# A change to a kernel

A Trainium2 kernel in raw Bass. Each change is traced through the code before it is run; then its result is given, and at the end why.

## The reference

~~~python
import numpy as np
import jax
import jax.numpy as jnp
def _softmax(x, axis=-1):
    return jax.nn.softmax(x, axis=axis)
def _gelu(x):
    return jax.nn.gelu(x, approximate=True)
def _silu(x):
    return jax.nn.silu(x)
def _sigmoid(x):
    return jax.nn.sigmoid(x)
def _layernorm(x, axis=-1, eps=1e-05):
    m = jnp.mean(x, axis=axis, keepdims=True)
    v = jnp.var(x, axis=axis, keepdims=True)
    return (x - m) / jnp.sqrt(v + eps)
def _scatter_add(tgt, idx, src, axis=0):
    return tgt.at[idx].add(src)
def _segment_sum(src, seg, n):
    return jax.ops.segment_sum(src, seg, n)
kernel_name = 'mk_adj_resnorm_d1_adj_r2_442dab'
def setup_inputs(seed: int=0):
    np.random.seed(seed)
    _w = jnp.asarray
    def _rec_inputs():
        import jax
        import jax.numpy as jnp
        _gk = jax.random.key(seed)
        x = -9.806e-05 + 1 * jax.random.normal(jax.random.fold_in(_gk, 1), (4096, 128), jnp.float32)
        _a = jax.random.bernoulli(jax.random.fold_in(_gk, 2), 0.000976562, (4096, 4096))
        _a = jnp.logical_or(_a, jnp.swapaxes(_a, -1, -2))
        _a = jnp.logical_or(_a, jnp.eye(4096, dtype=bool))
        adj = _a.astype(jnp.int32)
        return (x, adj)
    x, adj = _rec_inputs()
    def _L0_gnn_setup():
        import jax, jax.numpy as jnp
        import numpy as np
        NEG_INF = -9000000000000000.0
        LEAKY_SLOPE = 0.2
        key = jax.random.key(seed)
        k1, k2, k3, k4 = jax.random.split(key, 4)
        N, dim = (2048, 128)
        hidden = jax.random.normal(k1, (N, dim), dtype=jnp.float32)
        adj = jax.random.randint(k2, (N, N), 0, 5)
        W = jax.random.normal(k3, (4, dim), dtype=jnp.float32) * (1.0 / np.sqrt(dim))
        b = jax.random.normal(k4, (4,), dtype=jnp.float32) * 0.01
        return {'hidden': hidden, 'adj': adj, 'W': W, 'b': b}
    _L0_gnn_all = _L0_gnn_setup()
    _L0_gnn_in = {k: v for k, v in _L0_gnn_all.items() if k in ('W', 'b')}
    del _L0_gnn_all
    return {'x': x, 'adj': adj, 'L0_gnn_W': _L0_gnn_in['W'], 'L0_gnn_b': _L0_gnn_in['b']}
def reference(x, adj, L0_gnn_W, L0_gnn_b):
    import jax
    import jax.numpy as jnp
    def _L0_gnn_ref(hidden, adj, W, b):
        import jax, jax.numpy as jnp
        import numpy as np
        NEG_INF = -9000000000000000.0
        LEAKY_SLOPE = 0.2
        hw = hidden[None, :, :] * W[:, None, :]
        e = jnp.einsum('knd,md->knm', hw, hidden) + b[:, None, None]
        e = jax.nn.leaky_relu(e, negative_slope=LEAKY_SLOPE)
        neg = jnp.asarray(NEG_INF, dtype=e.dtype)
        alpha = jnp.where(adj == 1, e[0], neg)
        alpha = jnp.where(adj == 2, e[1], alpha)
        alpha = jnp.where(adj == 3, e[2], alpha)
        alpha = jnp.where(adj == 4, e[3], alpha)
        alpha = jax.nn.softmax(alpha, axis=-1)
        return alpha @ hidden
    x = _layernorm(x + _L0_gnn_ref(x, adj, L0_gnn_W, L0_gnn_b), axis=-1)
    return x
_drawn_inputs = setup_inputs
def setup_inputs(seed=0):
    import zlib
    import numpy as np
    out = dict(_drawn_inputs(seed))
    spreads = {}
    factors = {'L0_gnn_b': 50.318}
    for name, (base, spread) in spreads.items():
        noise = np.random.default_rng([zlib.crc32(name.encode()), seed]).standard_normal(out[name].shape)
        drawn = base * np.exp(spread * noise) if base else spread * noise
        out[name] = jnp.asarray(drawn.astype(out[name].dtype))
    for name, factor in factors.items():
        out[name] = (out[name] * factor).astype(out[name].dtype)
    return out
~~~

## The kernel

This version passes the check below. Parts that the changes do not touch are left out, as marked.

~~~python
import concourse.bass as bass
from concourse import mybir
from contextlib import ExitStack
P = 128
BANK = 512
SLOPE = 0.2
EPS = 1e-5
NEG = -9000000000000000.0
BIG = 2.0 ** 63
X_SCALE = 16.0
XW_SCALE = 64.0
PROB_SCALE = 4096.0
SCORE_SCALE = X_SCALE * XW_SCALE
PAD = 2.0 ** -20
TINY_SUM = 1e-30
FLAG_SCORE = 1e15
FLAG_PART = 32768.0
UNITS = 8
def graph_attention(nc, x_d, adj_d, w_d, b_d, out_d):
    f32, f16, bf16, i32 = mybir.dt.float32, mybir.dt.float16, mybir.dt.bfloat16, mybir.dt.int32
    ALU, ACT, AX = mybir.AluOpType, mybir.ActivationFunctionType, mybir.AxisListType
    N, D = x_d.shape
    HEADS = w_d.shape[0]
    TILES = N // P
    PAIRS = TILES // 2
    HALF = 2 * BANK
    QUARTERS = N // HALF
    BLOCKS = BANK // P
# ... lines 29 to 33 left out
    with ctx:
        def sb(name, shape, dt):
            return ctx.enter_context(nc.sbuf_tensor(name, shape, dt))
        def ps(name, shape, dt):
            return ctx.enter_context(nc.psum_tensor(name, shape, dt))
        def sem(name):
            return ctx.enter_context(nc.semaphore(name))
        x = sb("x", [P, TILES, D], f32)
        xparts = sb("xparts", [P, TILES, 2 * D], f16)
        xT_hi = sb("xT_hi", [P, N], f16)
        xT_lo = sb("xT_lo", [P, N], f16)
        xwT_hi = sb("xwT_hi", [P, N], f16)
        xwT_lo = sb("xwT_lo", [P, N], f16)
# ... lines 47 to 55 left out
        b_all = sb("b_all", [P, HEADS], f32)
        w_scaled = sb("w_scaled", [P, 1], f32)
        relu_bias = sb("relu_bias", [P, 1], f32)
        chunk_max = sb("chunk_max", [P, 2, QUARTERS], f32)
# ... lines 60 to 66 left out
        scaled_sum = sb("scaled_sum", [P, 2, QUARTERS], f32)
        row_sum = sb("row_sum", [P, 2], f32)
        inv_sum = sb("inv_sum", [P, 2], f32)
        y_hi = sb("y_hi", [P, 2, D], f32)
        y = sb("y", [P, 2, D], f32)
        stats = sb("stats", [P, 2, 6], f32)
        mean_var = sb("mean_var", [P, 2, 2], f32)
        var_eps = sb("var_eps", [P, 2], f32)
        rstd = sb("rstd", [P, 2], f32)
        warm = sb("warm", [P, 1], f32)
        minus_half = sb("minus_half", [P, 1], f32)
        normed = sb("normed", [P, 2, D], f32)
        flag_parts = sb("flag_parts", [P, 2 * QUARTERS + 1], f32)
        flag_scaled = sb("flag_scaled", [P, 2 * QUARTERS + 1], f32)
        flag_row = sb("flag_row", [P, 1], f32)
        flag_max = sb("flag_max", [P, 1], f32)
        flag_word = sb("flag_word", [P, 1], i32)
        score_ps = ps("score_ps", [P, 2, HALF], f32)
        work_ps = ps("work_ps", [P, 4, BANK], f32)
        trans_ps = work_ps[:, 0:3, :]
        mixed_ps = work_ps[:, 3, :]
        x_loaded = [sem(f"x_loaded{c}") for c in range(QUARTERS)]
        w_loaded = sem("w_loaded")
        b_loaded = sem("b_loaded")
        cleared = sem("cleared")
        ident_ready = sem("ident_ready")
        xparts_hi = sem("xparts_hi")
        xparts_ready = sem("xparts_ready")
        xT_ready = sem("xT_ready")
        xT_hi_ready = sem("xT_hi_ready")
        xT_split = sem("xT_split")
        adj_begun = sem("adj_begun")
        bias_ready = sem("bias_ready")
        passed = sem("passed")
        adj_loaded = [sem(f"adj_loaded{s}") for s in range(2)]
        mask_ready = sem("mask_ready")
        mask_last_ready = sem("mask_last_ready")
        scores_ready = sem("scores_ready")
        masked_ready = sem("masked_ready")
        relu_ready = sem("relu_ready")
        leaky_ready = sem("leaky_ready")
        max_kept = sem("max_kept")
        max_part_ready = sem("max_part_ready")
        max_pad_ready = sem("max_pad_ready")
# ... lines 111 to 149 left out
        def back(r, lag):
            return (r - lag) // UNITS, (r - lag) % UNITS
        def exists(tile):
            return not isinstance(tile, int) or 0 <= tile < TILES
        def first(tile, n=1):
            return isinstance(tile, int) and tile < n
        def over_pairs(eng, pair, peeled, drained=2):
            for j in range(peeled):
                pair(j)
            with eng.Fori(peeled, PAIRS) as j:
                pair(j)
            for j in range(PAIRS, PAIRS + drained):
                pair(j)
        def set_up_ps(c):
            return score_ps[:, c, :] if c < 2 else \
                work_ps[:, 2 * c - 4:2 * c - 2, :].rearrange("p a b -> p (a b)")
        def settled(eng):
            eng.sem_inc(passed, 1)
        OWN_MASKS = QUARTERS - 1
        T_LAG = 12
        HI_LAG = T_LAG
        LO_LAG = T_LAG + 1
        MIX_LAG = T_LAG + 2
        EXP_LAG = 10
        @block.sync
        def _(sp):
            n = TILES // QUARTERS
            for c in range(QUARTERS):
                sp.dma_start(x[:, n * c:n * c + n, :], x_rows[:, n * c:n * c + n, :]).then_inc(x_loaded[c], 16)
                if c == 1:
                    sp.dma_start(adj[:, 0, 0:N // 2], adj_tiles[:, 0, 0:N // 2]).then_inc(adj_begun, 16)
            sp.dma_start(adj[:, 0, N // 2:N], adj_tiles[:, 0, N // 2:N]).then_inc(adj_loaded[0], 16)
            sp.dma_start(adj[:, 1, :], adj_tiles[:, 1, :]).then_inc(adj_loaded[1], 16)
            STORE_LAG = 5
            def pair(j):
                for s in range(2):
                    i = 2 * j + s
                    if exists(i) and not first(i, 2):
                        sp.wait_ge(mask_ready, OWN_MASKS * (i - 1))
                        sp.wait_ge(mask_last_ready, i - 1)
                        sp.dma_start(adj[:, s, :], adj_tiles[:, bass.ds(i, 1), :]).then_inc(adj_loaded[s], 16)
                    k = i - STORE_LAG
                    if exists(k):
                        store(k, 1 - s)
            def store(k, s):
                sp.wait_ge(norm_ready, k + 1)
                sp.dma_start(out_tiles[:, bass.ds(k, 1), :], normed[:, s, :]).then_inc(stored[s], 16)
            over_pairs(sp, pair, peeled=3, drained=3)
            for s in range(2):
                sp.wait_ge(stored[s], 16 * PAIRS)
            sp.wait_ge(flag_ready, 1)
            general = sp.value_load(flag_word[0:1, 0:1], min_val=0, max_val=1)
            with sp.If(general > 0):
                with sp.Fori(0, TILES) as t:
                    sp.dma_start(adj[:, 0, :], adj_tiles[:, bass.ds(t, 1), :]).then_inc(g_adj, 16)
                    sp.wait_ge(g_norm, t + 1)
                    sp.dma_start(out_tiles[:, bass.ds(t, 1), :], normed[:, 0, :]).then_inc(g_stored, 16)
                sp.wait_ge(g_stored, 16 * TILES)
            sp.nop()
        @block.gpsimd
        def _(pool):
# ... lines 211 to 213 left out
            nc.gpsimd.affine_select(out=ident[:, :], in_=ident[:, :], compare_op=ALU.not_equal, fill=1.0, base=0,
                                    pattern=[[-1, P]], channel_multiplier=1).then_inc(ident_ready, 1)
            def make_mask(i, s):
                pool.wait_ge(adj_loaded[s], 8 * (i - s) + 16)
                if not first(i, 2):
                    pool.wait_ge(masked_ready, QUARTERS * i - QUARTERS)
                settled(pool)
                nc.gpsimd.tensor_scalar(mask_last[:, s, :], adj[:, s, N - HALF:N], -1.0, BIG,
                                        ALU.add, ALU.mult).then_inc(mask_last_ready, 1)
            def leaky(i, s, c):
                q = QUARTERS * i + c
                part = probs[:, s, HALF * c:HALF * c + HALF]
                pool.wait_ge(relu_ready, q + 1)
                nc.gpsimd.tensor_tensor(part, part, relu[:, c % 2, :], ALU.add).then_inc(leaky_ready, 1)
            def layer_norm(i, s):
                pool.wait_ge(var_ready, i + 1)
# ... lines 230 to 239 left out
                nc.gpsimd.tensor_scalar(normed[:, s, :], y[:, s, :], mean_var[:, s, 0:1], rstd[:, s:s + 1],
                                        ALU.subtract, ALU.mult).then_inc(norm_ready, 1)
            make_mask(0, 0)
            def pair(j):
                for s in range(2):
                    i = 2 * j + s
                    for c in range(QUARTERS):
                        if exists(i):
                            leaky(i, s, c)
                        if exists(i) and c == QUARTERS - 1:
                            nc.gpsimd.tensor_copy(row_max[:, bass.ds(i, 1)],
                                                  chunk_max[:, s, QUARTERS - 1:QUARTERS]).then_inc(max_kept, 1)
                        if c == 1 and exists(i - 3):
                            layer_norm(i - 3, 1 - s)
                        if c == 1 and exists(i + 1):
                            make_mask(i + 1, 1 - s)
# ... lines 256 to 262 left out
            nc.gpsimd.partition_all_reduce(flag_max[:, :], flag_row[:, :], P,
                                           bass.bass_isa.ReduceOp.max).then_inc(flag_step_pool, 1)
            pool.wait_ge(flag_step_pool, 1)
            nc.gpsimd.tensor_scalar(flag_word[:, :], flag_max[:, :], 1.0, None, ALU.is_gt).then_inc(flag_ready, 1)
# ... lines 267 to 269 left out
            with pool.If(general > 0):
                for s in range(2):
                    pool.wait_ge(stored[s], 16 * PAIRS)
                with pool.Fori(0, TILES) as t:
                    pool.wait_ge(g_var, t + 1)
                    settled(pool)
                    nc.gpsimd.tensor_scalar(var_eps[:, 0:1], mean_var[:, 0, 1:2], EPS, None,
                                            ALU.add).then_inc(g_pool, 1)
                    pool.wait_ge(g_pool, 2 * t + 1)
                    nc.gpsimd.tensor_tensor(rstd[:, 0:1], var_eps[:, 0:1], minus_half[:, :],
                                            ALU.pow).then_inc(g_pool, 1)
                    pool.wait_ge(g_pool, 2 * t + 2)
                    settled(pool)
                    nc.gpsimd.tensor_scalar(normed[:, 0, :], y[:, 0, :], mean_var[:, 0, 0:1], rstd[:, 0:1],
                                            ALU.subtract, ALU.mult).then_inc(g_norm, 1)
                    pool.wait_ge(g_stored, 16 * t + 16)
            pool.nop()
        @block.tensor
        def _(pe):
            pe.wait_ge(ident_ready, 1)
            for c in range(QUARTERS):
                pe.wait_ge(x_loaded[c], 16)
                for k in range(HALF // P):
                    last = nc.tensor.transpose(set_up_ps(c)[:, P * k:P * k + P], x[:, HALF // P * c + k, :],
                                               ident[:, :])
                last.then_inc(xT_ready, 1)
            def scores(j, r):
                off, u = back(r, 0)
                i = 2 * j + off
                if not exists(i):
                    return
                c, h = u // 2, u % 2
                if isinstance(j, int) and j == 0 and off == 0 and h == 0:
                    pe.wait_ge(xT_split, c + 1)
                if h == 0 and not (isinstance(i, int) and QUARTERS * i + c < 2):
                    pe.wait_ge(masked_ready, QUARTERS * i + c - 1)
                out = score_ps[:, c % 2, h * BANK:h * BANK + BANK]
                cols = slice(u * BANK, u * BANK + BANK)
                rows = bass.ds(P * i, P)
                nc.tensor.matmul(out, xwT_hi[:, rows], xT_hi[:, cols], start=True, stop=False)
                nc.tensor.matmul(out, xwT_hi[:, rows], xT_lo[:, cols], start=False, stop=False)
                nc.tensor.matmul(out, xwT_lo[:, rows], xT_hi[:, cols], start=False, stop=True)\
                    .then_inc(scores_ready, 1)
            def transposes(j, r):
                off, g = back(r, T_LAG)
                i = 2 * j + off
                if not exists(i):
                    return
                if g % 2 == 0:
                    pe.wait_ge(probs_ready, QUARTERS * i + g // 2 + 1)
                if g >= 3 or not first(i):
                    pe.wait_ge(low_ready, UNITS * i + g - (2 if g >= 3 else 4 if g == 2 else 1))
                for k in range(BLOCKS):
                    m = g * BANK + k * P
                    last = nc.tensor.transpose(trans_ps[:, g % 3, P * k:P * k + P], probs[:, off % 2, m:m + P],
                                               ident[:, :])
                last.then_inc(transposed, 1)
            def mix(j, r):
                off, g = back(r, MIX_LAG)
                i = 2 * j + off
                if not exists(i) or g == 0:
                    return
                if g == 1:
                    if first(i):
                        pe.wait_ge(xparts_ready, QUARTERS)
                    else:
                        pe.wait_ge(y_ready, i)
                    mix_unit(i, 0)
                mix_unit(i, g)
            def mix_unit(i, g):
                pe.wait_ge(low_ready, UNITS * i + g + 1)
                for k in range(BLOCKS):
                    m = g * BLOCKS + k
                    hi = probT_hi[:, g % 4, P * k:P * k + P]
                    lo = probT_lo[:, g % 4, P * k:P * k + P]
                    nc.tensor.matmul(mixed_ps[:, 0:2 * D], hi, xparts[:, m, :], start=(m == 0), stop=False,
                                     skip_group_check=True)
                    last = nc.tensor.matmul(mixed_ps[:, 0:D], lo, xparts[:, m, 0:D], start=False,
                                            stop=(m == TILES - 1), skip_group_check=True)
                last.then_inc(mixed, 1)
            def pair(j):
                for r in range(2 * UNITS):
                    scores(j, r)
                    transposes(j, r)
                    mix(j, r)
            over_pairs(pe, pair, peeled=2)
            pe.wait_ge(flag_ready, 1)
            general = pe.value_load(flag_word[0:1, 0:1], min_val=0, max_val=1)
            with pe.If(general > 0):
                for c in range(QUARTERS):
                    if c >= 2:
                        pe.wait_ge(g_xT, c - 1)
                    for k in range(HALF // P):
                        last = nc.tensor.transpose(score_ps[:, c % 2, P * k:P * k + P],
                                                   x[:, HALF // P * c + k, :], ident[:, :])
                    last.then_inc(g_transposed, 1)
                pe.wait_ge(g_xT, QUARTERS)
                with pe.Fori(0, TILES) as t:
                    pe.wait_ge(g_xw, t + 1)
                    for n in range(HEADS * UNITS):
                        u, k = n // HEADS, n % HEADS
                        if n >= 2:
                            pe.wait_ge(g_read, HEADS * UNITS * t + n - 1)
                        nc.tensor.matmul(score_ps[:, n % 2, 0:BANK], relu[:, 0, P * k:P * k + P],
                                         probs[:, 1, u * BANK:u * BANK + BANK], start=True, stop=True)\
                            .then_inc(g_scores, 1)
                    pe.wait_ge(g_probs, t + 1)
                    for g in range(UNITS):
                        for k in range(BLOCKS):
# ... lines 379 to 381 left out
                        last.then_inc(g_probT, 1)
                        pe.wait_ge(g_copied, UNITS * t + g + 1)
                        for k in range(BLOCKS):
                            m = g * BLOCKS + k
                            last = nc.tensor.matmul(mixed_ps[:, 0:D], relu[:, 1, P * k:P * k + P],
                                                    x[:, m, :], start=(m == 0), stop=(m == TILES - 1))
                        last.then_inc(g_mixed, 1)
            pe.nop()
        @block.scalar
        def _(act):
            act.dma_start(w_col[:, :], w_d.rearrange("k d -> d k"), allow_slow_non_contiguous=True).then_inc(w_loaded, 16)
            act.dma_start(b_all[:, :], b_d.rearrange("(a k) -> a k", a=1).broadcast_to([P, HEADS]))\
                .then_inc(b_loaded, 16)
            act.wait_ge(cleared, 2)
            nc.scalar.activation(warm[:, :], minus_half[:, :], ACT.Exp)
            for c in range(QUARTERS):
                cols = slice(HALF * c, HALF * c + HALF)
                act.wait_ge(xT_ready, c + 1)
                nc.scalar.activation(xT_hi[:, cols], set_up_ps(c), ACT.Copy, scale=X_SCALE).then_inc(xT_hi_ready, 1)
                if c == 0:
                    act.wait_ge(bias_ready, 2)
                nc.scalar.activation(xwT_hi[:, cols], set_up_ps(c), ACT.Copy, scale=w_scaled[:, :])\
                    .then_inc(xT_hi_ready, 1)
            for c in range(QUARTERS):
                rows = slice(TILES // QUARTERS * c, TILES // QUARTERS * (c + 1))
                act.wait_ge(x_loaded[c], 16)
                nc.scalar.activation(xparts[:, rows, 0:D], x[:, rows, :], ACT.Copy, scale=X_SCALE)\
                    .then_inc(xparts_hi, 1)
            def do_relu(j, r):
                off, u = back(r, 3)
                i = 2 * j + off
                if u % 2 or not exists(i):
                    return
                q = QUARTERS * i + u // 2
                c = u // 2
                act.wait_ge(masked_ready, q + 1)
                if not (isinstance(q, int) and q < 2):
                    act.wait_ge(leaky_ready, q - 1)
                nc.scalar.activation(relu[:, c % 2, :], probs[:, off % 2, HALF * c:HALF * c + HALF], ACT.Relu,
                                     bias=relu_bias[:, :], scale=1.0 / SLOPE - 1.0).then_inc(relu_ready, 1)
            def do_exp(j, r):
                off, u = back(r, EXP_LAG)
                i = 2 * j + off
                if u % 2 or not exists(i):
                    return
                s, c = off % 2, u // 2
                if c == 0:
                    act.wait_ge(shift_ready, i + 1)
                    if not first(i, 2):
                        act.wait_ge(sum_ready, i - 1)
                act.wait_ge(leaky_ready, QUARTERS * i + c + 1)
                part = probs[:, s, HALF * c:HALF * c + HALF]
                nc.scalar.activation(part, part, ACT.Exp, bias=shift[:, s:s + 1], scale=SLOPE / SCORE_SCALE,
                                     accum_out=part_sum[:, s, c:c + 1]).then_inc(probs_ready, 1)
            def do_high(j, r):
                off, g = back(r, HI_LAG)
                i = 2 * j + off
                if not exists(i):
                    return
                act.wait_ge(transposed, UNITS * i + g + 1)
                if not (isinstance(i, int) and UNITS * i + g < 4):
                    act.wait_ge(mixed, UNITS * i + g - 3)
                nc.scalar.activation(probT_hi[:, g % 4, :], trans_ps[:, g % 3, :], ACT.Copy,
                                     scale=PROB_SCALE).then_inc(high_ready, 1)
            def pair(j):
                for r in range(2 * UNITS):
                    do_high(j, r)
                    do_relu(j, r)
                    do_exp(j, r)
            over_pairs(act, pair, peeled=2)
            act.wait_ge(flag_ready, 1)
            general = act.value_load(flag_word[0:1, 0:1], min_val=0, max_val=1)
            with act.If(general > 0):
                for c in range(QUARTERS):
                    act.wait_ge(g_transposed, c + 1)
                    nc.scalar.activation(probs[:, 1, HALF * c:HALF * c + HALF], score_ps[:, c % 2, :],
                                         ACT.Copy).then_inc(g_xT, 1)
                with act.Fori(0, TILES) as t:
                    act.wait_ge(g_alpha, t + 1)
                    nc.scalar.activation(probs[:, 0, :], probs[:, 0, :], ACT.Exp, bias=shift[:, 0:1],
                                         accum_out=part_sum[:, 0, 0:1]).then_inc(g_probs, 1)
                    for g in range(UNITS):
                        act.wait_ge(g_probT, UNITS * t + g + 1)
                        if g:
                            act.wait_ge(g_mixed, UNITS * t + g)
                        nc.scalar.activation(relu[:, 1, 0:BANK], trans_ps[:, 0, :], ACT.Copy).then_inc(g_copied, 1)
            act.nop()
        @block.vector
        def _(dve):
            dve.wait_ge(w_loaded, 16)
            nc.vector.tensor_scalar(w_scaled[:, :], w_col[:, 0:1], XW_SCALE, None, ALU.mult).then_inc(bias_ready, 1)
            dve.wait_ge(b_loaded, 16)
            nc.vector.tensor_scalar(relu_bias[:, :], b_all[:, 0:1], (1.0 / SLOPE - 1.0) * SCORE_SCALE, None,
                                    ALU.mult).then_inc(bias_ready, 1)
            dve.wait_ge(bias_ready, 2)
            def split(c):
                cols = slice(HALF * c, HALF * c + HALF)
                dve.wait_ge(xT_hi_ready, 2 * c + 2)
                nc.vector.scalar_tensor_tensor(out=xT_lo[:, cols], in0=set_up_ps(c), scalar=X_SCALE,
                                               in1=xT_hi[:, cols], op0=ALU.mult, op1=ALU.subtract)
                nc.vector.scalar_tensor_tensor(out=xwT_lo[:, cols], in0=set_up_ps(c), scalar=w_scaled[:, :],
                                               in1=xwT_hi[:, cols], op0=ALU.mult, op1=ALU.subtract)\
                    .then_inc(xT_split, 1)
            split(0)
            split(1)
            def do_x_low(c):
                rows = slice(TILES // QUARTERS * c, TILES // QUARTERS * (c + 1))
                dve.wait_ge(xparts_hi, c + 1)
                nc.vector.scalar_tensor_tensor(out=xparts[:, rows, D:2 * D], in0=x[:, rows, :], scalar=X_SCALE,
                                               in1=xparts[:, rows, 0:D], op0=ALU.mult, op1=ALU.subtract)\
                    .then_inc(xparts_ready, 1)
            def do_low(j, r):
                off, g = back(r, LO_LAG)
                i = 2 * j + off
                if not exists(i):
                    return
                dve.wait_ge(high_ready, UNITS * i + g + 1)
                if not (isinstance(i, int) and UNITS * i + g < 4):
                    dve.wait_ge(mixed, UNITS * i + g - 3)
                nc.vector.scalar_tensor_tensor(out=probT_lo[:, g % 4, :], in0=trans_ps[:, g % 3, :], scalar=PROB_SCALE,
                                               in1=probT_hi[:, g % 4, :], op0=ALU.mult, op1=ALU.subtract)\
                    .then_inc(low_ready, 1)
            def do_mask(j, r):
                off, u = back(r, 1)
                i = 2 * j + off
                if u % 2 or not exists(i):
                    return
                c, s = u // 2, off % 2
                if c == OWN_MASKS:
                    return
                if first(i) and c == 0:
                    dve.wait_ge(adj_begun, 16)
# ... lines 514 to 517 left out
                nc.vector.tensor_scalar(mask[:, c % 2, :], adj[:, s, HALF * c:HALF * c + HALF], -1.0, BIG,
                                        ALU.add, ALU.mult).then_inc(mask_ready, 1)
            def do_masked(j, r):
                off, u = back(r, 2)
# ... lines 522 to 543 left out
            def do_max(j, r, step):
                off, u = back(r, (8, 9, 9)[step])
                i = 2 * j + off
                if u or not exists(i):
                    return
                s = off % 2
                m = chunk_max[:, s, QUARTERS - 1:QUARTERS]
                if step == 0:
                    dve.wait_ge(masked_ready, QUARTERS * i + QUARTERS)
                    nc.vector.tensor_scalar(max_part[:, s:s + 1], m, PAD / SCORE_SCALE, None,
                                            ALU.mult).then_inc(max_part_ready, 1)
                    nc.vector.tensor_scalar(max_relu[:, s:s + 1], m, 1.0 / SLOPE - 1.0, relu_bias[:, :],
                                            ALU.mult, ALU.add).then_inc(max_relu_ready, 1)
                    dve.wait_ge(max_part_ready, i + 1)
                    nc.vector.scalar_tensor_tensor(out=max_pad[:, s:s + 1], in0=m, scalar=-PAD / SCORE_SCALE,
                                                   in1=max_part[:, s:s + 1], op0=ALU.mult, op1=ALU.max)\
                        .then_inc(max_pad_ready, 1)
                elif step == 1:
                    dve.wait_ge(max_relu_ready, i + 1)
                    nc.vector.scalar_tensor_tensor(out=max_sum[:, s:s + 1], in0=max_relu[:, s:s + 1], scalar=0.0,
                                                   in1=m, op0=ALU.max, op1=ALU.add).then_inc(max_sum_ready, 1)
                else:
                    dve.wait_ge(max_sum_ready, i + 1)
                    dve.wait_ge(max_pad_ready, i + 1)
                    nc.vector.scalar_tensor_tensor(out=shift[:, s:s + 1], in0=max_sum[:, s:s + 1],
                                                   scalar=-SLOPE / SCORE_SCALE, in1=max_pad[:, s:s + 1],
                                                   op0=ALU.mult, op1=ALU.subtract).then_inc(shift_ready, 1)
            def do_tail(j, r, step):
                off, u = back(r, (18, 19, 22, 22, 23, 24)[step])
                i = 2 * j + off
                if u or not exists(i):
                    return
                s = off % 2
                if step == 0:
                    dve.wait_ge(probs_ready, QUARTERS * i + QUARTERS)
                    nc.vector.tensor_scalar(scaled_sum[:, s, :], part_sum[:, s, :], X_SCALE * PROB_SCALE, TINY_SUM,
                                            ALU.mult, ALU.add, accum_out=row_sum[:, s:s + 1]).then_inc(sum_ready, 1)
                elif step == 1:
                    dve.wait_ge(sum_ready, i + 1)
                    nc.vector.reciprocal(inv_sum[:, s:s + 1], row_sum[:, s:s + 1]).then_inc(inv_ready, 1)
                elif step == 2:
                    dve.wait_ge(inv_ready, i + 1)
                    dve.wait_ge(mixed, UNITS * i + UNITS)
                    nc.vector.scalar_tensor_tensor(out=y_hi[:, s, :], in0=mixed_ps[:, 0:D],
                                                   scalar=inv_sum[:, s:s + 1],
                                                   in1=x[:, bass.ds(i, 1), :].rearrange("p a d -> p (a d)"),
                                                   op0=ALU.mult, op1=ALU.add).then_inc(y_hi_ready, 1)
                elif step == 3:
                    dve.wait_ge(y_hi_ready, i + 1)
                    if not first(i, 2):
                        dve.wait_ge(norm_ready, i - 1)
                    nc.vector.scalar_tensor_tensor(out=y[:, s, :], in0=mixed_ps[:, D:2 * D],
                                                   scalar=inv_sum[:, s:s + 1], in1=y_hi[:, s, :],
                                                   op0=ALU.mult, op1=ALU.add).then_inc(y_ready, 1)
                elif step == 4:
                    dve.wait_ge(y_ready, i + 1)
                    nc.vector.bn_stats(stats[:, s, :], y[:, s, :]).then_inc(stats_ready, 1)
                else:
                    dve.wait_ge(stats_ready, i + 1)
                    settled(dve)
                    nc.vector.bn_aggr(mean_var[:, s, :], stats[:, s, :]).then_inc(var_ready, 1)
            def do_range_flag(n):
                part = (xT_hi, xwT_hi)[n // QUARTERS][:, HALF * (n % QUARTERS):HALF * (n % QUARTERS) + HALF]
                nc.vector.tensor_reduce(flag_parts[:, n:n + 1], part, AX.X, ALU.max,
                                        apply_absolute_value=True).then_inc(flag_step, 1)
            def do_flags():
                n = 2 * QUARTERS
                dve.wait_ge(max_kept, TILES)
                nc.vector.tensor_reduce(flag_parts[:, n:n + 1], row_max[:, :], AX.X, ALU.max,
                                        apply_absolute_value=True).then_inc(flag_step, 1)
                dve.wait_ge(flag_step, n + 1)
                nc.vector.tensor_scalar(flag_scaled[:, 0:n], flag_parts[:, 0:n], 1.0 / FLAG_PART, None,
                                        ALU.mult).then_inc(flag_step, 1)
                nc.vector.tensor_scalar(flag_scaled[:, n:n + 1], flag_parts[:, n:n + 1], 1.0 / FLAG_SCORE, None,
                                        ALU.mult).then_inc(flag_step, 1)
                dve.wait_ge(flag_step, n + 3)
                nc.vector.tensor_reduce(flag_row[:, :], flag_scaled[:, :], AX.X, ALU.max).then_inc(flag_local, 1)
            def pair(j):
                for r in range(2 * UNITS):
                    do_tail(j, r, 2)
                    do_low(j, r)
                    do_tail(j, r, 3)
                    do_tail(j, r, 4)
                    do_tail(j, r, 5)
                    do_max(j, r, 1)
                    do_mask(j, r)
                    do_masked(j, r)
                    do_max(j, r, 2)
                    do_tail(j, r, 0)
                    do_tail(j, r, 1)
                    if isinstance(j, int) and j == 0 and r in (1, 2):
                        split(r + 1)
                    if isinstance(j, int) and j == 0 and r in (5, 7, 9, 11):
                        do_x_low((r - 5) // 2)
                    if isinstance(j, int) and j == 1 and r % 2 == 1:
                        do_range_flag(r // 2)
                    if isinstance(j, int) and j == PAIRS and r == 3:
                        do_flags()
                    do_max(j, r, 0)
            over_pairs(dve, pair, peeled=2)
            dve.wait_ge(flag_ready, 1)
            general = dve.value_load(flag_word[0:1, 0:1], min_val=0, max_val=1)
            with dve.If(general > 0):
                dve.wait_ge(norm_ready, TILES)
                STEPS = HEADS + UNITS * (3 + 3 * HEADS) + 4
                with dve.Fori(0, TILES) as t:
                    done = 0
                    def own(instruction):
                        nonlocal done
                        done += 1
                        instruction.then_inc(g_dve, 1)
                        dve.wait_ge(g_dve, STEPS * t + done)
                    dve.wait_ge(g_xT, QUARTERS)
                    dve.wait_ge(g_adj, 16 * t + 16)
                    for k in range(HEADS):
                        own(nc.vector.tensor_scalar(relu[:, 0, P * k:P * k + P],
                                                    probs[:, 1, bass.ds(P * t, P)],
                                                    w_col[:, k:k + 1], None, ALU.mult))
                    nc.vector.tensor_copy(row_sum[:, 1:2], row_sum[:, 0:1]).then_inc(g_xw, 1)
                    for u in range(UNITS):
# ... lines 664 to 681 left out
                    nc.vector.tensor_scalar(shift[:, 0:1], chunk_max[:, 0, 0:1], -1.0, None,
                                            ALU.mult).then_inc(g_alpha, 1)
                    dve.wait_ge(g_probs, t + 1)
                    own(nc.vector.reciprocal(inv_sum[:, 0:1], part_sum[:, 0, 0:1]))
# ... lines 686 to 694 left out
                    STEPS_USED = done
                assert STEPS_USED == HEADS + UNITS * (3 + 3 * HEADS) + 4, STEPS_USED
            dve.nop()
_INS = ["x", "adj", "L0_gnn_W", "L0_gnn_b"]
def kernel(**inputs):
# ... lines 700 to 705 left out
    for name in _INS:
        a = np.ascontiguousarray(inputs[name])
        arrays[f"in_{name}"] = a
        args.append(nc.dram_tensor(f"in_{name}", a.shape, mb.dt.from_np(a.dtype), kind="ExternalInput").ap())
    out = nc.dram_tensor("out", inputs["x"].shape, mb.dt.float32, kind="ExternalOutput").ap()
# ... lines 711 to 713 left out
~~~

## The check

Each version is built for the chip and then run in the instruction-level simulator with its race detector on. The run must end, and the outputs must be finite and agree with the reference within bounds. A version can fail by a data race, a semaphore race, a deadlock, NaN or inf, wrong values, a read of memory that it has not written, or a refusal by the build. The simulator fills memory that was never written with NaN and refuses most reads of bytes that still belong to an earlier tile.

## Change 1, to the kernel above

~~~diff
--- before.py
+++ after.py
@@ -76,8 +76,8 @@
         warm = sb("warm", [P, 1], f32)
         minus_half = sb("minus_half", [P, 1], f32)
         normed = sb("normed", [P, 2, D], f32)
-        flag_parts = sb("flag_parts", [P, 2 * QUARTERS + 1], f32)
-        flag_scaled = sb("flag_scaled", [P, 2 * QUARTERS + 1], f32)
+        flag_parts = sb("flag_parts", [P, 2 * PAIRS + 1], f32)
+        flag_scaled = sb("flag_scaled", [P, 2 * PAIRS + 1], f32)
         flag_row = sb("flag_row", [P, 1], f32)
         flag_max = sb("flag_max", [P, 1], f32)
         flag_word = sb("flag_word", [P, 1], i32)
@@ -95,6 +95,10 @@
         xT_ready = sem("xT_ready")
         xT_hi_ready = sem("xT_hi_ready")
         xT_split = sem("xT_split")
+        xwT_hi_begun = sem("xwT_hi_begun")
+        xwT_begun = sem("xwT_begun")
+        xwT_hi_ready = sem("xwT_hi_ready")
+        xwT_split = sem("xwT_split")
         adj_begun = sem("adj_begun")
         bias_ready = sem("bias_ready")
         passed = sem("passed")
@@ -161,8 +165,11 @@
             for j in range(PAIRS, PAIRS + drained):
                 pair(j)
         def set_up_ps(c):
-            return score_ps[:, c, :] if c < 2 else \
-                work_ps[:, 2 * c - 4:2 * c - 2, :].rearrange("p a b -> p (a b)")
+            return work_ps[:, 2 * (c % 2):2 * (c % 2) + 2, :].rearrange("p a b -> p (a b)")
+        def xw_columns(c):
+            return slice(P if c == 0 else HALF * c, HALF * c + HALF)
+        def in_set_up_ps(c):
+            return set_up_ps(c)[:, P if c == 0 else 0:HALF]
         def settled(eng):
             eng.sem_inc(passed, 1)
         OWN_MASKS = QUARTERS - 1
@@ -286,21 +293,30 @@
             pool.nop()
         @block.tensor
         def _(pe):
-            pe.wait_ge(ident_ready, 1)
-            for c in range(QUARTERS):
+            def make_xT(c):
                 pe.wait_ge(x_loaded[c], 16)
+                if c >= 2:
+                    pe.wait_ge(xT_split, c - 1)
+                    pe.wait_ge(xwT_split, c - 1)
                 for k in range(HALF // P):
                     last = nc.tensor.transpose(set_up_ps(c)[:, P * k:P * k + P], x[:, HALF // P * c + k, :],
                                                ident[:, :])
                 last.then_inc(xT_ready, 1)
+            pe.wait_ge(ident_ready, 1)
+            make_xT(0)
+            make_xT(1)
             def scores(j, r):
                 off, u = back(r, 0)
                 i = 2 * j + off
                 if not exists(i):
                     return
                 c, h = u // 2, u % 2
-                if isinstance(j, int) and j == 0 and off == 0 and h == 0:
+                if first(i) and h == 0:
                     pe.wait_ge(xT_split, c + 1)
+                if u == 0 and first(i):
+                    pe.wait_ge(xwT_begun, 1)
+                elif u == 0 and first(i, 2):
+                    pe.wait_ge(xwT_split, 1)
                 if h == 0 and not (isinstance(i, int) and QUARTERS * i + c < 2):
                     pe.wait_ge(masked_ready, QUARTERS * i + c - 1)
                 out = score_ps[:, c % 2, h * BANK:h * BANK + BANK]
@@ -315,6 +331,9 @@
                 i = 2 * j + off
                 if not exists(i):
                     return
+                if g == 0 and first(i):
+                    pe.wait_ge(xT_split, QUARTERS)
+                    pe.wait_ge(xwT_split, QUARTERS)
                 if g % 2 == 0:
                     pe.wait_ge(probs_ready, QUARTERS * i + g // 2 + 1)
                 if g >= 3 or not first(i):
@@ -350,6 +369,8 @@
             def pair(j):
                 for r in range(2 * UNITS):
                     scores(j, r)
+                    if isinstance(j, int) and j == 0 and r in (3, 5):
+                        make_xT(r // 2 + 1)
                     transposes(j, r)
                     mix(j, r)
             over_pairs(pe, pair, peeled=2)
@@ -394,19 +415,31 @@
                 .then_inc(b_loaded, 16)
             act.wait_ge(cleared, 2)
             nc.scalar.activation(warm[:, :], minus_half[:, :], ACT.Exp)
-            for c in range(QUARTERS):
-                cols = slice(HALF * c, HALF * c + HALF)
+            def xT_high(c):
                 act.wait_ge(xT_ready, c + 1)
-                nc.scalar.activation(xT_hi[:, cols], set_up_ps(c), ACT.Copy, scale=X_SCALE).then_inc(xT_hi_ready, 1)
+                nc.scalar.activation(xT_hi[:, HALF * c:HALF * c + HALF], set_up_ps(c), ACT.Copy,
+                                     scale=X_SCALE).then_inc(xT_hi_ready, 1)
+            def xwT_high(c):
                 if c == 0:
-                    act.wait_ge(bias_ready, 2)
-                nc.scalar.activation(xwT_hi[:, cols], set_up_ps(c), ACT.Copy, scale=w_scaled[:, :])\
-                    .then_inc(xT_hi_ready, 1)
-            for c in range(QUARTERS):
+                    act.wait_ge(xwT_begun, 1)
+                else:
+                    act.wait_ge(xT_split, c + 1)
+                nc.scalar.activation(xwT_hi[:, xw_columns(c)], in_set_up_ps(c), ACT.Copy,
+                                     scale=w_scaled[:, :]).then_inc(xwT_hi_ready, 1)
+            def x_high(c):
                 rows = slice(TILES // QUARTERS * c, TILES // QUARTERS * (c + 1))
                 act.wait_ge(x_loaded[c], 16)
                 nc.scalar.activation(xparts[:, rows, 0:D], x[:, rows, :], ACT.Copy, scale=X_SCALE)\
                     .then_inc(xparts_hi, 1)
+            xT_high(0)
+            act.wait_ge(bias_ready, 2)
+            nc.scalar.activation(xwT_hi[:, 0:P], set_up_ps(0)[:, 0:P], ACT.Copy, scale=w_scaled[:, :])\
+                .then_inc(xwT_hi_begun, 1)
+            xT_high(1)
+            xwT_high(0)
+            x_high(0)
+            x_high(1)
+            xwT_high(1)
             def do_relu(j, r):
                 off, u = back(r, 3)
                 i = 2 * j + off
@@ -448,6 +481,11 @@
                     do_high(j, r)
                     do_relu(j, r)
                     do_exp(j, r)
+                    if isinstance(j, int) and j == 0 and r in (5, 7):
+                        xwT_high(r // 2)
+                    if isinstance(j, int) and j == 0 and r in (3, 5):
+                        xT_high(r // 2 + 1)
+                        x_high(r // 2 + 1)
             over_pairs(act, pair, peeled=2)
             act.wait_ge(flag_ready, 1)
             general = act.value_load(flag_word[0:1, 0:1], min_val=0, max_val=1)
@@ -474,16 +512,35 @@
             nc.vector.tensor_scalar(relu_bias[:, :], b_all[:, 0:1], (1.0 / SLOPE - 1.0) * SCORE_SCALE, None,
                                     ALU.mult).then_inc(bias_ready, 1)
             dve.wait_ge(bias_ready, 2)
-            def split(c):
+            def split_xT(c):
                 cols = slice(HALF * c, HALF * c + HALF)
-                dve.wait_ge(xT_hi_ready, 2 * c + 2)
+                dve.wait_ge(xT_hi_ready, c + 1)
                 nc.vector.scalar_tensor_tensor(out=xT_lo[:, cols], in0=set_up_ps(c), scalar=X_SCALE,
-                                               in1=xT_hi[:, cols], op0=ALU.mult, op1=ALU.subtract)
-                nc.vector.scalar_tensor_tensor(out=xwT_lo[:, cols], in0=set_up_ps(c), scalar=w_scaled[:, :],
-                                               in1=xwT_hi[:, cols], op0=ALU.mult, op1=ALU.subtract)\
+                                               in1=xT_hi[:, cols], op0=ALU.mult, op1=ALU.subtract)\
                     .then_inc(xT_split, 1)
-            split(0)
-            split(1)
+            def split_xwT(c):
+                dve.wait_ge(xwT_hi_ready, c + 1)
+                nc.vector.scalar_tensor_tensor(out=xwT_lo[:, xw_columns(c)], in0=in_set_up_ps(c),
+                                               scalar=w_scaled[:, :], in1=xwT_hi[:, xw_columns(c)],
+                                               op0=ALU.mult, op1=ALU.subtract).then_inc(xwT_split, 1)
+            split_xT(0)
+            dve.wait_ge(xwT_hi_begun, 1)
+            nc.vector.scalar_tensor_tensor(out=xwT_lo[:, 0:P], in0=set_up_ps(0)[:, 0:P], scalar=w_scaled[:, :],
+                                           in1=xwT_hi[:, 0:P], op0=ALU.mult, op1=ALU.subtract)\
+                .then_inc(xwT_begun, 1)
+            def do_set_up(r):
+                if r == 1:
+                    split_xT(1)
+                elif r == 3:
+                    split_xwT(0)
+                elif r == 4:
+                    split_xwT(1)
+                    split_xT(2)
+                elif r == 6:
+                    split_xT(3)
+                    split_xwT(2)
+                elif r == 8:
+                    split_xwT(3)
             def do_x_low(c):
                 rows = slice(TILES // QUARTERS * c, TILES // QUARTERS * (c + 1))
                 dve.wait_ge(xparts_hi, c + 1)
@@ -602,12 +659,13 @@
                     dve.wait_ge(stats_ready, i + 1)
                     settled(dve)
                     nc.vector.bn_aggr(mean_var[:, s, :], stats[:, s, :]).then_inc(var_ready, 1)
-            def do_range_flag(n):
-                part = (xT_hi, xwT_hi)[n // QUARTERS][:, HALF * (n % QUARTERS):HALF * (n % QUARTERS) + HALF]
-                nc.vector.tensor_reduce(flag_parts[:, n:n + 1], part, AX.X, ALU.max,
+            def do_range_flag(j, n):
+                share = N // PAIRS
+                part = (xT_hi, xwT_hi)[n][:, bass.ds(share * j, share)]
+                nc.vector.tensor_reduce(flag_parts[:, bass.ds(2 * j + n, 1)], part, AX.X, ALU.max,
                                         apply_absolute_value=True).then_inc(flag_step, 1)
             def do_flags():
-                n = 2 * QUARTERS
+                n = 2 * PAIRS
                 dve.wait_ge(max_kept, TILES)
                 nc.vector.tensor_reduce(flag_parts[:, n:n + 1], row_max[:, :], AX.X, ALU.max,
                                         apply_absolute_value=True).then_inc(flag_step, 1)
@@ -631,12 +689,12 @@
                     do_max(j, r, 2)
                     do_tail(j, r, 0)
                     do_tail(j, r, 1)
-                    if isinstance(j, int) and j == 0 and r in (1, 2):
-                        split(r + 1)
-                    if isinstance(j, int) and j == 0 and r in (5, 7, 9, 11):
-                        do_x_low((r - 5) // 2)
-                    if isinstance(j, int) and j == 1 and r % 2 == 1:
-                        do_range_flag(r // 2)
+                    if isinstance(j, int) and j == 0:
+                        do_set_up(r)
+                    if isinstance(j, int) and j == 0 and r in (9, 10, 11, 12):
+                        do_x_low(r - 9)
+                    if not (isinstance(j, int) and j >= PAIRS) and r in (13, 15):
+                        do_range_flag(j, (r - 13) // 2)
                     if isinstance(j, int) and j == PAIRS and r == 3:
                         do_flags()
                     do_max(j, r, 0)
~~~

### Trace

1. The hunks in order.
 - `flag_parts` and `flag_scaled` grow from 9 to 33 columns.
 - Four semaphores are added: `xwT_hi_begun`, `xwT_begun`, `xwT_hi_ready`, `xwT_split`.
 - `set_up_ps(c)` moves wholly into `work_ps`, banks 0-1 for even c and 2-3 for odd c. `xw_columns` and `in_set_up_ps` are new.
 - Tensor queue: `make_xT(c)` runs twice up front and again after `scores` at r = 3 and 5. New waits appear in `scores` and `transposes`.
 - Scalar queue: set-up is split into `xT_high`, `xwT_high`, `x_high` and a 128-column first slice, partly moved into pair 0.
 - Vector queue: `split` becomes `split_xT` and `split_xwT`, plus a first slice and `do_set_up(r)`. `do_x_low` moves to r = 9..12.
 - `do_range_flag(j, n)` runs in every pair over 256 columns. `do_flags` uses n = 32.

2. Flags. N = 4096 and PAIRS = 16, so `share` is 256. For j = 0, r = 13 reads `xT_hi` 0:256 into column 0, and r = 15 reads `xwT_hi` 0:256 into column 1. For j = 7 the columns are 14 and 15; for j = 15 they are 30 and 31, from 3840:4096. The guard skips j = 16 and 17. That gives 32 increments of `flag_step`, and `do_flags` writes column 32, waits 33, adds two and waits 35. Every column is written before it is read. Both source tensors are complete by r = 8 of pair 0, and the vector queue has waited on `xT_hi_ready` 4 and `xwT_hi_ready` 4. The counts agree.

3. Column cover of `xwT`. The first slice writes 0:128, `xw_columns(0)` is 128:1024, and c = 1, 2, 3 give 1024:2048, 2048:3072 and 3072:4096. `in_set_up_ps(0)` takes 128:1024 of the view, so both sides have 896 columns. No column is left unwritten.

4. Does `scores` read anything early? For i = 0, u = 0 the waits are `xT_split` 1 and `xwT_begun` 1, which cover rows 0:128 and columns 0:1024. At u = 2, 4, 6 the waits are `xT_split` 2, 3, 4. Tile 1 (r = 8) waits `xwT_split` 1, which covers rows 128:256. Tile 2 and later follow r = 12 of pair 0, where `pe.wait_ge(xwT_split, QUARTERS)` has passed. Each split follows its high part, so high and low halves are both present.

5. Reuse of `work_ps`. `make_xT(2)` overwrites banks 0-1 after `xT_split` 1 and `xwT_split` 1. The second comes from `split_xwT(0)`, which waited `xwT_hi_ready` 1, itself after `xwT_begun`. All four readers and the first slice are thus finished. `make_xT(3)` overwrites banks 2-3 after both counts reach 2. The main transposes into banks 0..2 and `mixed_ps` in bank 3 start behind counts of 4. These reuses are ordered.

6. Can the new waits form a cycle? Pair 0 by hand:
 - Vector r = 1: `split_xT(1)` needs `xT_hi_ready` 2. The scalar queue reaches it after the first slice, and `make_xT(1)` needs only its load.
 - Vector r = 3: `split_xwT(0)` needs `xwT_hi_ready` 1, behind `xwT_begun`, already given.
 - Vector r = 4: `split_xwT(1)` needs `xwT_high(1)`, which waits `xT_split` 2 from r = 1. `split_xT(2)` needs `xT_high(2)` at scalar r = 3, after relu 0 and `make_xT(2)`. That transpose needs the splits of r = 3 at the latest.
 - Vector r = 6: `split_xT(3)` needs scalar r = 5. There relu 1 needs masked 2 (masked runs before `do_set_up` at r = 4), `xwT_high(2)` needs `xT_split` 3, and `make_xT(3)` needs counts of 2.
 - Vector r = 8: `split_xwT(3)` needs scalar r = 7, where `xwT_high(3)` waits `xT_split` 4 from r = 6.

 `do_masked` is partly left out, so its exact waits are not seen; with its chunk's scores required, tensor r = 3, 5, 7 all come soon enough. The new waits at tensor r = 12 need only vector r = 8. No cycle appears. `do_x_low` at 9..12 needs `xparts_hi` 1..4, given by scalar r = 5, before the `xparts_ready` wait at tensor r = 15.

7. Do the scalar and vector engines ever use one PSUM bank together? The Trainium skill's PSUM page says two different engines on one bank × quadrant in the same cycle raise a collision, reads against reads included. Each overlap is therefore tested.
 - `xwT_high(c)` for c ≥ 1 waits `xT_split` c + 1, so it follows `split_xT(c)`, and `split_xwT(c)` follows it. Ordered.
 - `xwT_high(0)` waits `xwT_begun`, after both vector reads of banks 0-1. Ordered.
 - The first slice is `nc.scalar.activation(xwT_hi[:, 0:P], set_up_ps(0)[:, 0:P], ...)`. Right before it stand `xT_high(0)` and `act.wait_ge(bias_ready, 2)`. On the vector side `split_xT(0)` waits `xT_hi_ready` 1, which `xT_high(0)` gives, and reads all of banks 0-1.

8. Is anything else ordering that pair? The vector engine's next wait, `dve.wait_ge(xwT_hi_begun, 1)`, stands after `split_xT(0)`. `bias_ready` 2 comes from the vector queue before `split_xT(0)`, so it orders nothing here. The moment `xT_high(0)` completes, both instructions are released: a 128-column scalar read of bank 0 and a 1024-column vector read starting in bank 0, on all partitions. The old `split` waited `2 * c + 2`, so both scalar reads preceded any vector read; that wait is gone. No semaphore separates the two reads.

9. How firm is that? Both accesses are reads, so the bytes themselves would be right in a plain memory model. The waits on `xT_split` in `xwT_high` carry no data dependence and serve only bank order, which this slice lacks. Whether the race detector counts a read beside a read as a bank conflict is not shown by the printed lines.

10. Operand legality. The new scalar and vector set-up instructions read f32 PSUM and write f16 SBUF, with one PSUM input per vector instruction. The pointer scalar `w_scaled` is behind `bias_ready` 2 on both queues. The added SBUF is 192 bytes per partition. These close.

11. Weighing. Values, cover, counts and progress hold. The one fault is the unordered scalar and vector reads of `work_ps` bank 0 at the first slice, released by the same increment. The forecast is a PSUM bank conflict reported as a data race; the doubt is whether read against read is reported.

Verdict before the run: it fails with a data race (chance of passing: 42 in 100).

### Result

The version failed with a data race.

~~~text
PsumBankConflict: PSUM bank conflict (core 0): DVE READ(work_ps) and the earlier Activation READ(work_ps) both use PSUM bank 4, partitions 0-31, and nothing orders them: the earlier instruction is Activation instruction #5 and engine DVE is only synchronized with Activation instructions through #4.
Prior Instruction I-1815 : ACT Activation wait:S[bias_ready]>=2 out=[dt.float16@xwT_hi_set:[[4096, 128], [1, 128]]] in=[dt.float32@work_ps_set:[[2048, 128], [1, 128]], 0, dt.float32@w_scaled_set:[[1, 128], [1, 1]], 0] func=ActivationFunctionType.Copy  update:S[xwT_hi_begun]++1
Current Instruction I-2298 : DVE TensorScalarPtr wait:S[xT_hi_ready]>=1 out=[dt.float16@xT_lo_set:[[4096, 128], [1, 1024]]] in=[dt.float32@work_ps_set:[[2048, 128], [1, 1024]], 16, dt.float16@xT_hi_set:[[4096, 128], [1, 1024]]] op0=AluOpType.mult reverse0=False op1=AluOpType.subtract reverse1=False apply_transpose=False is_tensor_scalar_addr=False is_scalar_tensor_tensor=True is_tensor_tensor_scan=False negate_second_output=False  update:S[xT_split]++1
~~~

## Trying a fix

Steps 7 and 8 found this fault. Activation instruction #5 (I-1815) is their first slice; the DVE read I-2298 is `split_xT(0)`, synchronized only through #4, `xT_high(0)`. Bank 4 is the first bank of `work_ps`. Moving `xwT_hi_begun` ahead of `split_xT(0)` supplies the missing order.

~~~diff
--- before.py
+++ after.py
@@ -524,6 +524,6 @@
                                                scalar=w_scaled[:, :], in1=xwT_hi[:, xw_columns(c)],
                                                op0=ALU.mult, op1=ALU.subtract).then_inc(xwT_split, 1)
+            dve.wait_ge(xwT_hi_begun, 1)
             split_xT(0)
-            dve.wait_ge(xwT_hi_begun, 1)
             nc.vector.scalar_tensor_tensor(out=xwT_lo[:, 0:P], in0=set_up_ps(0)[:, 0:P], scalar=w_scaled[:, :],
                                            in1=xwT_hi[:, 0:P], op0=ALU.mult, op1=ALU.subtract)\
~~~

Both vector reads of the first view now follow the scalar slice, and `xwT_high(0)` still follows them through `xwT_begun`. The moved wait needs only `xT_ready` 1 and `bias_ready` 2, both given without it, so no cycle arises. No count changes. The other bank reuses in `work_ps` have waits on both sides. A second fault in the left-out lines, or in the loop over pairs, remains the main doubt. Chance of passing: 90 in 100.

The patched version passed the check.

The run confirms that the moved wait removes the reported conflict and that the set-up ends; the patched version was not run on a chip. It cures the fault, giving up only the overlap of the slice with `split_xT(0)`. In place of the moved wait, a scalar wait for `xT_split` 1 before the slice would order them the other way. The forecast's "needs only" leaves out `act.wait_ge(cleared, 2)`, which `xT_high(0)` already stands behind.

## Why change 1 failed

The deciding rule comes from the message and from the Trainium skill's PSUM page: two engines on one bank and quadrant at once collide, reads against reads included, with an error status and mostly wrong data for colliding readers. Before the change `dve.wait_ge(xT_hi_ready, 2 * c + 2)` put both scalar reads of a chunk ahead of the vector reads. A run on a chip would go wrong in this way if the reads overlapped in time; none was made.

The trace in hindsight. The forecast was right, and by the right cause. Steps 7 and 8 decided it. The result settles step 9's doubt: the checker does report a read beside a read. Steps 8 and 11 are inexact in saying that one increment releases both reads: the scalar slice waits for `bias_ready` and its turn in the scalar queue, and only the vector read waits for `xT_hi_ready`; the lack of order is as forecast. Recounted: 33 flag columns with waits of 33 and 35, 896 columns in the shortened slice, and 192 added bytes per partition (24 more columns in two f32 tensors) all hold. Step 6 rested partly on `do_masked`, which is left out; the patched version, with the same set-up order otherwise, ran to its end, so no cycle arose.

To carry over. When a change splits a PSUM evacuation shared by ScalarE and VectorE into smaller pieces, check for each new read that it is ordered against the other engine's reads and writes of the same bank on the same 32-partition quadrants, even when no data passes between them.
